# A change to a kernel

A Trainium2 kernel in raw Bass. Each change is traced through the code before it is run; then its result is given, and at the end why.

## The inputs

The reference program's inputs, by name, type and shape:

~~~text
x: float32 [8, 256, 256]
cond_8: float32 [8, 8]
L0_cond_skill_gate: float32 [8, 256, 1024]
L0_cond_skill_up: float32 [8, 256, 1024]
L0_cond_skill_down: float32 [8, 1024, 256]
L0_cond_shared_gate: float32 [256, 1024]
L0_cond_shared_up: float32 [256, 1024]
L0_cond_shared_down: float32 [1024, 256]
L0_attn_in_proj_weight: float32 [768, 256]
L0_attn_in_proj_bias: float32 [768]
L0_attn_out_w: float32 [256, 256]
L0_attn_out_b: float32 [256]
L0_cond2_W_base: float32 [256, 256]
L0_cond2_b_base: float32 [256]
L0_cond2_As: float32 [8, 16, 256]
L0_cond2_Bs: float32 [8, 256, 16]
L0_ffn_Ws1: float32 [256, 1024]
L0_ffn_bs1: float32 [1024]
L0_ffn_Ws2: float32 [512, 256]
L0_ffn_bs2: float32 [256]
L0_ffn_We1: float32 [12, 256, 1536]
L0_ffn_be1: float32 [12, 1536]
L0_ffn_We2: float32 [12, 768, 256]
L0_ffn_be2: float32 [12, 256]
L0_ffn_Wr: float32 [256, 12]
L0_ffn_br: float32 [12]
~~~

## The kernel

This version passes the check below. Parts that the changes do not touch are left out, as marked.

~~~python
from contextlib import ExitStack
import numpy as np
import concourse.bass as bass
from concourse import mybir
F32 = mybir.dt.float32
F32R = mybir.dt.float32r
I32 = mybir.dt.int32
U32 = mybir.dt.uint32
ALU = mybir.AluOpType
ACT = mybir.ActivationFunctionType
AX_X = mybir.AxisListType.X
ds = bass.ds
P = 128
B, S, D = 8, 256, 256
T = B * S
C = D // P
# ... lines 17 to 20 left out
CHUNK = 3 * PIECE
# ... lines 22 to 26 left out
SG = 4
SGP = S // SG
GRP = 16
NG = SGP // GRP
SGT = SGP * B
# ... lines 32 to 35 left out
ES = 256
# ... lines 37 to 39 left out
BLK = 512
# ... lines 41 to 52 left out
S_W, S_ROW, S_N = D, D + 1, D + 2
V_BQ, V_BK, V_OB, V_BB, V_BA, V_BG, V_W = 0, 2, 4, 6, 8, 12, 16
# ... lines 55 to 71 left out
def stage_cond(nc, k):
    with ExitStack() as ctx:
# ... lines 74 to 79 left out
        RING = 4
# ... lines 81 to 103 left out
        x_raw = [sb(f"x_raw{i}", [P, C, S]) for i in range(2)]
# ... lines 105 to 122 left out
        x_in = [sem(f"x_in{i}") for i in range(2)]
# ... lines 124 to 139 left out
        U = ES // P
# ... lines 141 to 143 left out
        def _(sp):
# ... lines 145 to 148 left out
            def first_x(b):
                sp.dma_start(x_raw[b][:, :, :], k.xT[:, :, b * S:(b + 1) * S]).then_inc(x_in[b], 16)
# ... lines 151 to 165 left out
            def next_x(b, half):
                sp.wait_ge(x_lo_ok, b - 1)
                sp.dma_start(x_raw[half][:, :, :], k.xT[:, :, ds(b * S, S)]).then_inc(x_in[half], 16)
            with sp.Fori(0, STEPS - 1) as it:
# ... lines 170 to 175 left out
            sp.dma_start(k.vec_sb[:, :], k.vec).then_inc(par_in, 16)
# ... lines 177 to 184 left out
        def _(pool):
# ... lines 186 to 195 left out
            with pool.Fori(0, NT) as t:
# ... lines 197 to 201 left out
        def _(act):
            act.wait_ge(route, 1)
            act.wait_ge(cond_in, 16)
            act.activation(ex[:, :], cond[:, :], ACT.Exp, bias=neg_top[:, 0:1], accum_out=ex_sum[:, 0:1]).then_inc(exped, 1)
            def weight_heads(slot, raw, landed):
                act.wait_ge(raw_in[raw], landed)
                for i in range(3):
                    act.activation(w_hi[:, slot, i * PIECE:(i + 1) * PIECE],
                                   w_raw[raw][:, i * PIECE:(i + 1) * PIECE], ACT.Copy).then_inc(w_hi_ok, 1)
            def x_heads(half, landed):
                act.wait_ge(x_in[half], landed)
                act.activation(x_hi[half][:, :, :], x_raw[half][:, :, :], ACT.Copy).then_inc(x_hi_ok, 1)
# ... lines 214 to 217 left out
            def step(it, last):
                for q in range(NQ):
                    half, ql = divmod(q, BQ)
                    act.wait_ge(gu_ok, it * NQ + q + 1)
                    act.activation(g_act[q % 2][:, :], ps_g[q % 2][:, :], ACT.Gelu_apprx_tanh).then_inc(gelu_ok, 1)
                    act.wait_ge(hid_ok, it * NQ + q + 3)
                    act.wait_ge(down_ok, it * NQ + q + 1)
                    act.activation(h_hi[q % 2][:, :], hid[q % 2][:, :], ACT.Copy).then_inc(h_hi_ok, 1)
                    n = ql - 1
                    if 0 <= n < XP:
                        if n >= RING:
                            act.wait_ge(down_ok, it * NQ + half * BQ + n + 3)
                        weight_heads(n % RING, n % RING, it * (2 * XP // RING * 16) + 16 * (half * XP // RING + n // RING + 2))
                    if ql == BQ - 2 and not (last and half == 1):
                        x_heads(1 - half, it * 16 + 16 * (1 + half))
            with act.Fori(0, STEPS - 1) as it:
                step(it, False)
            step(STEPS - 1, True)
        @block.vector
        def _(dve):
# ... lines 238 to 251 left out
            then(dve.tensor_tensor(pair_sum[:, :], top[:, 0:1], top[:, 1:2], ALU.add))
# ... lines 253 to 257 left out
            then(dve.tensor_tensor(wk3[:, 1:MLPS], wk1[:, :], wk[:, :], ALU.add))
            def weight_tails(slot, raw, heads):
                for i in range(3):
                    dve.wait_ge(w_hi_ok, heads + i + 1)
                    cols = slice(i * PIECE, (i + 1) * PIECE)
                    dve.tensor_tensor(w_lo[:, slot, cols], w_raw[raw][:, cols], w_hi[:, slot, cols].bitcast(F32),
                                      ALU.subtract).then_inc(w_lo_ok, 1)
            def x_tails(half, b):
                dve.wait_ge(x_hi_ok, b + 1)
                dve.tensor_tensor(x_lo[half][:, :, :], x_raw[half][:, :, :], x_hi[half][:, :, :].bitcast(F32),
# ... lines 268 to 275 left out
            def step(it, last):
                for q in range(NQ):
                    half, ql = divmod(q, BQ)
                    m = ql // COND_PAIRS
                    dve.wait_ge(gelu_ok, it * NQ + q + 1)
                    col = it * (2 * MLPS) + half * MLPS + m
                    w = w_col[:, col:col + 1] if last else w_col[:, ds(col, 1)]
                    dve.scalar_tensor_tensor(hid[q % 2][:, :], ps_u[q % 2][:, :], w, g_act[q % 2][:, :],
                                             ALU.mult, ALU.mult).then_inc(hid_ok, 1)
                    dve.wait_ge(h_hi_ok, it * NQ + q + 1)
                    dve.tensor_tensor(h_lo[q % 2][:, :], hid[q % 2][:, :], h_hi[q % 2][:, :].bitcast(F32),
                                      ALU.subtract).then_inc(h_lo_ok, 1)
                    n = ql - 1
                    if 0 <= n < XP:
                        weight_tails(n % RING, n % RING, it * (6 * XP) + 3 * (COND_PAIRS + half * XP + n))
                    if ql == BQ - 2 and not (last and half == 1):
                        x_tails(1 - half, it * 2 + half + 1)
                    if ql == BQ - 1:
                        b = it * 2 + half
                        dve.wait_ge(down_ok, it * NQ + q + 3)
                        out = k.c_sb[:, b, :, :] if last else k.c_sb[:, ds(b, 1), :, :].rearrange("p o c s -> p (o c) s")
                        dve.tensor_copy(out, ps_d[half][:, :, :]).then_inc(c_ok, 1)
            with dve.Fori(0, STEPS - 1) as it:
                step(it, False)
            step(STEPS - 1, True)
        @block.tensor
        def _(pe):
# ... lines 303 to 339 left out
                        mm = pe.matmul(o, wl, hh, start=False, stop=(ql == BQ - 1 and i == 1), skip_group_check=True)
                mm.then_inc(down_ok, 1)
            gate_up(0, 0)
            pe.wait_ge(ones_in, 16)
            pe.wait_ge(rows_in, 32)
            pe.matmul(ps_w[:, 0:B * MLPS], ident1[0:1, :], w_row[0:1, :], start=True, stop=True).then_inc(w_bc, 1)
            def step(it, last):
                for q in range(NQ):
                    if not (last and q == NQ - 1):
                        gate_up(it, q + 1)
                    down(it, q)
            with pe.Fori(0, STEPS - 1) as it:
                step(it, False)
            step(STEPS - 1, True)
def span(start, n):
    return slice(start, start + n) if isinstance(start, int) else ds(start, n)
def three(pe, o, sh, sl, mh, ml, first, last):
    pe.matmul(o, sh, mh, start=first, stop=False)
    pe.matmul(o, sh, ml, start=False, stop=False)
    return pe.matmul(o, sl, mh, start=False, stop=last)
def stage_attention(nc, k):
    with ExitStack() as ctx:
        def sb(name, shape, dt=F32):
            return ctx.enter_context(nc.sbuf_tensor("b_" + name, shape, dt))
        def ps(name, shape, dt=F32):
            return ctx.enter_context(nc.psum_tensor("b_" + name, shape, dt))
        def sem(name):
            return ctx.enter_context(nc.semaphore("b_" + name))
        ROWS = 32
# ... lines 369 to 374 stand in the diff
        SW = CHUNK // BLK
        w_hi = sb("w_hi", [P, WN], F32R)
        w_lo = sb("w_lo", [P, WN], F32R)
        sh_raw = sb("sh_raw", [P, CHUNK])
        c_hi = sb("c_hi", [P, C, SGT], F32R)
        c_lo = sb("c_lo", [P, C, SGT], F32R)
        x_raw = sb("x_raw", [P, C, B, SGP])
        qq = sb("qq", [P, C, SGT])
        qm = [sb(f"qm{i}", [P, C, 2, P]) for i in range(2)]
        kk = sb("kk", [P, C, SGT])
        v_raw = sb("v_raw", [P, NG, H // 2, 2, HD])
        v_hi = sb("v_hi", [P, NG, H // 2, 2, VW], F32R)
        v_lo = sb("v_lo", [P, NG, H // 2, 2, VW], F32R)
        sm = [sb(f"sm{i}", [P, 4, P]) for i in range(2)]
        sm_hi = [sb(f"sm_hi{i}", [P, 4, P], F32R) for i in range(4)]
        sm_lo = [sb(f"sm_lo{i}", [P, 4, P], F32R) for i in range(4)]
        frame = sb("frame", [P, 2, VW])
        num = sb("num", [P, C, P])
        den = sb("den", [P, C, P])
        rec = sb("rec", [P, C, P])
        an = [sb(f"an{i}", [P, C, P]) for i in range(2)]
        at_hi = sb("at_hi", [P, C, SGT], F32R)
        at_lo = sb("at_lo", [P, C, SGT], F32R)
        o_tmp = [sb(f"o_tmp{i}", [P, SGT]) for i in range(C)]
        ps_a = [ps(f"ps_a{i}", [P, SGT]) for i in range(2)]
        ps_s = [ps(f"ps_s{i}", [P, 4 * P]) for i in range(2)]
        ps_o = [ps(f"ps_o{i}", [VW, NJ, C, P]) for i in range(2)]
        cst_in = sem("cst_in")
        sh_in = sem("sh_in")
        x_in = sem("x_in")
        w_hi_ok = sem("w_hi_ok")
        w_lo_ok = sem("w_lo_ok")
        late_hi_ok = sem("late_hi_ok")
# ... lines 408 to 428 left out
        ahi_ok = sem("ahi_ok")
        alo_ok = sem("alo_ok")
        op_ok = sem("op_ok")
        o_ok = sem("o_ok")
        x2_ok = sem("x2_ok")
        block = ctx.enter_context(nc.Block())
        @block.sync
        def _(sp):
            sp.dma_start(sh_raw[:, :], k.shared_w[0]).then_inc(sh_in, 16)
            sp.dma_start(k.cst[:, :], k.consts).then_inc(cst_in, 16)
            x_v = k.xT.rearrange("p c (b s) -> p c b s", b=B)
            with sp.Fori(0, SG) as it:
                sp.wait_ge(x2_ok, it * 2 + 2)
                for c in range(C):
                    sp.dma_start(x_raw[:, c, :, :], x_v[:, c, :, ds(it * SGP, SGP)]).then_inc(x_in, 16)
            sp.wait_ge(cst_in, 16)
            sp.wait_ge(late_lo_ok, PW + SW)
            sp.dma_start(sh_raw[:, :], k.shared_w[1]).then_inc(sh_in, 16)
        def grouped(ap):
            return ap.rearrange("p b (g s) -> p g b s", g=NG)
        def block_of(it, c):
            return grouped(k.c_sb[:, :, c, span(it * SGP, SGP)])
        def by_group(ap):
            return ap.rearrange("p (g b s) -> p g b s", g=NG, b=B)
        def late_piece(i):
            if i < PW:
                cols = slice(i * BLK, (i + 1) * BLK)
                return k.lora_hi[:, cols], k.lora_lo[:, cols], k.attn_raw[:, W_B + i * BLK:W_B + (i + 1) * BLK]
            j, t = divmod(i - PW, SW)
# ... lines 458 to 463 stand in the diff
            pool.sem_inc(alo_ok, 2)
            pool.wait_ge(zero_ok, 3)
            pool.tensor_scalar(v_lo[:, :, :, :, :].rearrange("p g h o d -> p (g h) (o d)"),
                               frame[:, :, :].rearrange("p o d -> p (o d)").unsqueeze(1).broadcast_to(
                                   [P, NG * H // 2, 2 * VW]), 0.0, None, ALU.mult).then_inc(lo_zero_ok, 1)
            pool.wait_ge(lo_zero_ok, 1)
            def value_tails(it):
                for g in range(NG):
                    pool.wait_ge(v_hi_ok, it * NG + g + 1)
                    for o in range(2):
                        cols = slice(o * HD, (o + 1) * HD)
                        ins = pool.tensor_tensor(v_lo[:, g, :, o, cols], v_raw[:, g, :, o, :],
                                                 v_hi[:, g, :, o, cols].bitcast(F32), ALU.subtract)
                    ins.then_inc(v_lo_ok, 1)
            def attended_tails(it, g):
                pool.wait_ge(ahi_ok, it * NG + g + 1)
# ... lines 480 to 500 stand in the diff
                for c in range(C):
                    act.activation(by_group(c_hi[:, c, :]), block_of(it, c), ACT.Copy).then_inc(c_hi_ok, 1)
            def masked(it, n):
                g, j = divmod(n, NJ)
                head = C_HEADS + 2 * j
                act.activation(qm[n % 2][:, :, 0, :], qq[:, :, g * P:(g + 1) * P], ACT.Copy,
                               scale=k.head_sb[:, head:head + 1]).then_inc(qm_ok[0], 1)
            def queries_keys(it):
                for e in range(C):
                    act.wait_ge(pj_ok, it * 8 + e + 1)
                    act.wait_ge(s_ok, it * NS + 1)
                    act.wait_ge(qm_ok[1], it * NS + 1)
                    act.activation(qq[:, e, :], ps_a[e][:, :], ACT.Relu, bias=k.vec_sb[:, V_BQ + e:V_BQ + e + 1]
                                   ).then_inc(qk_ok, 1)
                act.wait_ge(qk_ok, it * 4 + 2)
                masked(it, 0)
                masked(it, 1)
                for e in range(C):
                    act.wait_ge(pj_ok, it * 8 + e + 3)
                    act.activation(kk[:, e, :], ps_a[e][:, :], ACT.Relu, bias=k.vec_sb[:, V_BK + e:V_BK + e + 1]
                                   ).then_inc(qk_ok, 1)
            def value_heads(it):
                for g in range(NG):
                    act.wait_ge(v_ok, it * NG + g + 1)
                    for o in range(2):
                        ins = act.activation(v_hi[:, g, :, o, o * HD:(o + 1) * HD], v_raw[:, g, :, o, :], ACT.Copy)
                    ins.then_inc(v_hi_ok, 1)
            def numerators(it, g):
                act.wait_ge(pv_ok, it * NS + (g + 1) * NJ + 4)
                act.wait_ge(n_ok, it * NG + g + 1)
                for j in range(NJ):
                    ins = act.activation(num[j * ROWS:(j + 1) * ROWS, :, :],
                                         ps_o[g % 2][0:ROWS, j, :, :], ACT.Copy)
                ins.then_inc(num_ok, 1)
# ... lines 535 to 541 stand in the diff
                    act.activation(sm_hi[n % 4][:, :, :], sm[n % 2][:, :, :], ACT.Copy).then_inc(sm_hi_ok, 1)
                    if n + 2 < NS:
                        act.wait_ge(s_ok, it * NS + n + 2)
                        masked(it, n + 2)
                    if n >= NJ + LAG and (n - LAG) % NJ == 0:
# ... lines 547 to 572 stand in the diff
                act.activation(w_hi[:, cols], k.attn_raw[:, cols], ACT.Copy).then_inc(w_hi_ok, 1)
# ... lines 574 to 582 stand in the diff
            dve.sem_inc(n_ok, 1)
            dve.sem_inc(den_ok, 2)
            dve.sem_inc(x2_ok, 2)
            dve.sem_inc(qm_ok[1], 1)
            mask = k.head_sb[:, C_MASK:C_MASK + P].unsqueeze(1).broadcast_to([P, 4, P])
            def c_tails(it):
                for c in range(C):
                    dve.wait_ge(c_hi_ok, it * 2 + c + 1)
                    dve.tensor_tensor(by_group(c_lo[:, c, :]), block_of(it, c), by_group(c_hi[:, c, :]).bitcast(F32),
                                      ALU.subtract).then_inc(c_lo_ok, 1)
            def masked(it, n):
                g, j = divmod(n, NJ)
                head = C_HEADS + 2 * j + 1
                dve.tensor_scalar(qm[n % 2][:, :, 1, :], qq[:, :, g * P:(g + 1) * P], k.head_sb[:, head:head + 1],
                                  None, ALU.mult).then_inc(qm_ok[1], 1)
            def first_masked(it):
                dve.wait_ge(qk_ok, it * 4 + 2)
                dve.wait_ge(s_ok, it * NS + 1)
                masked(it, 0)
                masked(it, 1)
            def values(it):
                for g in range(NG):
                    dve.wait_ge(pj_ok, it * 8 + g + 5)
                    dve.tensor_tensor(v_raw[:, g, :, :, :].rearrange("p h o d -> p (h o d)"), ps_a[g % 2][:, 0:D],
                                      k.rows_sb[:, R_BV:R_BV + D], ALU.add).then_inc(v_ok, 1)
            def norm(it, g, part):
                if part == 0:
                    dve.wait_ge(pv_ok, it * NS + (g + 1) * NJ + 4)
                if part < 2:
                    for j in (2 * part, 2 * part + 1):
                        ins = dve.tensor_scalar(den[j * ROWS:(j + 1) * ROWS, :, :], ps_o[g % 2][ROWS:VW, j, :, :],
                                                EPS, None, ALU.max)
                    if part == 1:
                        ins.then_inc(den_ok, 1)
                    return
                if part == 2:
                    dve.wait_ge(den_ok, it * NG + g + 3)
                dve.reciprocal(rec[:, part - 2, :], den[:, part - 2, :]).then_inc(rec_ok, 1)
                if part == 3:
                    dve.wait_ge(rec_ok, it * (2 * NG) + 2 * g + 2)
# ... lines 623 to 629 stand in the diff
                    dve.tensor_tensor(sm[n % 2][:, :, :], ps_s[n % 2][:, :].rearrange("p (h t) -> p h t", h=4), mask,
                                      ALU.mult).then_inc(m_ok, 1)
                    if n + 2 < NS:
# ... lines 633 to 657 stand in the diff
                dve.memset(frame[:, o, ROWS + o * HD:ROWS + (o + 1) * HD], 1.0).then_inc(zero_ok, 1)
            c_tails(0)
            for i in range(WN // BLK):
                cols = slice(i * BLK, (i + 1) * BLK)
                dve.wait_ge(w_hi_ok, i + 1)
                dve.tensor_tensor(w_lo[:, cols], k.attn_raw[:, cols], w_hi[:, cols].bitcast(F32), ALU.subtract
                                  ).then_inc(w_lo_ok, 1)
            first_masked(0)
            dve.wait_ge(zero_ok, 3)
            dve.tensor_copy(v_hi[:, :, :, :, :].rearrange("p g h o d -> p (g h) (o d)"),
# ... lines 668 to 676 stand in the diff
            pe.sem_inc(pv_ok, 4)
            pe.sem_inc(o_ok, 2)
            pe.sem_inc(num_ok, 2)
            def query_key(it, n):
                e, base = n % 2, (n // 2) * D
                if n < 2:
                    if not (isinstance(it, int) and it == 0):
                        pe.wait_ge(o_ok, it * 2 + n - 1)
                else:
                    pe.wait_ge(qk_ok, it * 4 + n - 1)
                for c in range(C):
                    cols = slice(c * 3 * D + base + e * P, c * 3 * D + base + (e + 1) * P)
                    mm = three(pe, ps_a[n % 2][:, :], w_hi[:, cols], w_lo[:, cols], c_hi[:, c, :], c_lo[:, c, :],
                               c == 0, c == C - 1)
                mm.then_inc(pj_ok, 1)
            def value(it, g):
                if g < 2:
                    pe.wait_ge(qk_ok, it * 4 + g + 3)
                else:
                    pe.wait_ge(v_ok, it * NG + g - 1)
                tok = slice(g * P, (g + 1) * P)
                for c in range(C):
                    cols = slice(c * 3 * D + 2 * D, (c + 1) * 3 * D)
                    mm = three(pe, ps_a[g % 2][:, 0:D], c_hi[:, c, tok], c_lo[:, c, tok], w_hi[:, cols], w_lo[:, cols],
                               c == 0, c == C - 1)
                mm.then_inc(pj_ok, 1)
            def scores(it, n):
                g, j = divmod(n, NJ)
                tok = slice(g * P, (g + 1) * P)
                if n == 0:
                    pe.wait_ge(qk_ok, it * 4 + 4)
                pe.wait_ge(qm_ok[0], it * NS + n + 1)
                pe.wait_ge(qm_ok[1], it * NS + n + 2)
                pe.wait_ge(m_ok, it * NS + n + 1)
                for e in range(C):
                    mm = pe.matmul(ps_s[n % 2][:, e * 2 * P:(e + 1) * 2 * P], kk[:, e, tok], qm[n % 2][:, e, :, :],
                                   start=True, stop=True)
                mm.then_inc(s_ok, 1)
            def pv(it, n):
                g, j = divmod(n, NJ)
                if j == 0:
                    pe.wait_ge(num_ok, it * NG + g + 1)
                    pe.wait_ge(den_ok, it * NG + g + 1)
                    pe.wait_ge(v_lo_ok, it * NG + g + 1)
                pe.wait_ge(sm_lo_ok, it * NS + n + 3)
                for e in range(C):
                    for o in range(2):
                        s, pair = 2 * e + o, e * (H // 4) + j
                        out = ps_o[g % 2][:, j, e, :]
                        vh, vl = v_hi[:, g, pair, o, :], v_lo[:, g, pair, o, :]
                        pe.matmul(out, vh, sm_hi[n % 4][:, s, :], start=(j % 2 == 0 and s == 0), stop=False,
                                  skip_group_check=True)
                        pe.matmul(out, vh, sm_lo[n % 4][:, s, :], start=False, stop=False, skip_group_check=True)
                        mm = pe.matmul(out, vl, sm_hi[n % 4][:, s, :], start=False, stop=(o == 1),
                                       skip_group_check=True)
                mm.then_inc(pv_ok, 1)
            def output(it, last):
                pe.wait_ge(alo_ok, it * NG + NG + 2)
                for e in range(C):
                    if not last:
                        pe.wait_ge(v_ok, it * NG + NG + NG - 1 + e)
                    for c in range(C):
                        cols = slice(W_O + c * D + e * P, W_O + c * D + (e + 1) * P)
# ... lines 740 to 750 stand in the diff
                pv(it, NS - 3)
                if not last:
                    query_key(it + 1, 1)
                pv(it, NS - 2)
                pv(it, NS - 1)
                if not last:
                    query_key(it + 1, 2)
                    query_key(it + 1, 3)
# ... lines 759 to 765 stand in the diff
                query_key(0, n)
            for g in range(NG):
# ... lines 768 to 776 stand in the diff
            return ctx.enter_context(nc.sbuf_tensor("c_" + name, shape, dt))
        def ps(name, shape, dt=F32):
            return ctx.enter_context(nc.psum_tensor("c_" + name, shape, dt))
        def sem(name):
            return ctx.enter_context(nc.semaphore("c_" + name))
        A0, L0 = W_A - W_B, W_L - W_B
        U = BLK // P
        router = sb("router", [P, C, E])
        lora_raw = sb("lora_raw", [P, B])
        lora_w = sb("lora_w", [P, B])
        x_hi = sb("x_hi", [P, C, T], F32R)
        x_lo = sb("x_lo", [P, C, T], F32R)
        ha = sb("ha", [P, BLK])
        ha_hi = sb("ha_hi", [P, BLK], F32R)
        ha_lo = sb("ha_lo", [P, BLK], F32R)
        y = sb("y", [P, C, BLK])
        logit = sb("logit", [P, U, E])
        lt = sb("lt", [P, U, E])
        top = sb("top", [P, U, 8])
        top_i = sb("top_i", [P, U, 8], U32)
        idx = sb("idx", [P, U, 2])
        ps_h = ps("ps_h", [P, BLK])
        ps_y = [ps(f"ps_y{i}", [P, BLK]) for i in range(C)]
        ps_l = ps("ps_l", [P, U, E])
        ps_t = [ps(f"ps_t{i}", [P, 2, D]) for i in range(2)]
        par_in = sem("par_in")
        lw_ok = sem("lw_ok")
        x_hi_ok = sem("x_hi_ok")
        x_lo_ok = sem("x_lo_ok")
# ... lines 806 to 821 left out
        def _(sp):
            sp.dma_start(lora_raw[:, :], k.lora_w).then_inc(par_in, 16)
            sp.dma_start(router[:, :, :], k.router).then_inc(par_in, 16)
        def cols_of(it):
            return span(it * BLK, BLK)
        def x2_of(it, c):
            return k.x2[:, c, it * 2:it * 2 + 2, :].rearrange("p b s -> p (b s)")
        @block.gpsimd
        def _(pool):
            pool.sem_inc(y_lo_ok, 2)
            with pool.Fori(0, NB) as it:
# ... lines 833 to 838 left out
        def _(act):
# ... lines 840 to 845 left out
            def outputs(it):
                for o in range(C):
                    act.wait_ge(ym_ok, it * 2 + o + 1)
                    act.wait_ge(y_lo_ok, it * 2 + o + 1)
                    act.activation(y[:, o, :], ps_y[o][:, :], ACT.Identity, bias=k.vec_sb[:, V_BB + o:V_BB + o + 1]
                                   ).then_inc(y_ok, 1)
                for o in range(C):
                    act.wait_ge(y_ok, it * 2 + o + 1)
                    act.activation(k.y_hi[:, o, span(it * BLK, BLK)], y[:, o, :], ACT.Copy).then_inc(y_hi_ok, 1)
            def second_copy(it):
                for i in range(2):
                    act.wait_ge(yn_ok, it * 2 + i + 3)
                    tiles = span(it * U + 2 * i, 2)
# ... lines 859 to 863 left out
            with act.Fori(0, NB - 1) as it:
# ... lines 865 to 870 left out
        def _(dve):
# ... lines 872 to 879 left out
            def hidden(it):
                dve.wait_ge(h_ok, it + 1)
                for b in range(2):
                    cols = slice(b * S, (b + 1) * S)
                    dve.tensor_scalar(ha[:, cols], ps_h[:, cols], lora_w[:, span(it * 2 + b, 1)], None, ALU.mult
# ... lines 885 to 887 left out
            def turned(it):
                for i in range(2):
                    dve.wait_ge(t_ok, it * 2 + i + 1)
                    dve.tensor_copy(k.y_nat[0][:, span(it * U + 2 * i, 2), 0:D], ps_t[i][:, :, :]).then_inc(yn_ok, 1)
            def choices(it):
                tiles = span(it * U, U)
                dve.wait_ge(lm_ok, it + 1)
                dve.tensor_tensor(logit[:, :, :], ps_l[:, :, :],
                                  k.rows_sb[:, R_BR:R_BR + E].unsqueeze(1).broadcast_to([P, U, E]), ALU.add
# ... lines 897 to 924 left out
            with dve.Fori(0, NB - 1) as it:
# ... lines 926 to 929 left out
        def _(pe):
# ... lines 931 to 969 left out
            with pe.Fori(0, NB - 1) as it:
# ... lines 971 to 974 left out
def stage_route(nc, k):
    with ExitStack() as ctx:
# ... lines 977 to 982 left out
        NI = HS // P
        U = BLK // P
        ITP = 2
        cst, vec, rows, one_hot = k.cst, k.vec_sb, k.rows_sb, k.one_hot
# ... lines 987 to 1004 left out
        x_raw = sb("x_raw", [P, C, BLK])
# ... lines 1006 to 1013 left out
        ps_a = [ps(f"ps_a{i}", [P, BLK]) for i in range(2)]
# ... lines 1015 to 1017 left out
        x_in = sem("x_in")
# ... lines 1019 to 1035 left out
        def _(sp):
            out_v = k.out[0:T, :].rearrange("(t p) d -> p t d", p=P)
            def load(it):
                for c in range(C):
                    sp.dma_start(x_raw[:, c, :], k.x2[:, c, span(it * 2, 2), :].rearrange("p b s -> p (b s)")
                                 ).then_inc(x_in, 16)
            def store(it):
                for i in range(2):
                    sp.wait_ge(base_ok, it * 2 + i + 3)
                    sp.dma_start(out_v[:, span(it * U + 2 * i, 2), :], base[i][:, :, :]).then_inc(base_out[i], 16)
# ... lines 1046 to 1048 left out
            with sp.Fori(0, NB - 1) as it:
# ... lines 1050 to 1056 left out
        def _(pool):
# ... lines 1058 to 1064 left out
        def _(act):
            act.activation(ex[:, :], k.dif[:, :], ACT.Exp).then_inc(exped, 1)
            with act.Fori(0, NB) as it:
                for i in range(NI):
                    act.wait_ge(ag_ok, it * NI + i + 1)
                    act.activation(g_act[i % 2][:, :], ps_g[i % 2][:, :], ACT.Gelu, bias=vec[:, V_BG + i:V_BG + i + 1]
# ... lines 1071 to 1075 left out
        def _(dve):
# ... lines 1077 to 1083 left out
            dve.tensor_tensor(both[:, :, :], one_hot[0][:, :, :], one_hot[1][:, :, :], ALU.add).then_inc(both_ok, 1)
            dve.wait_ge(exped, 1)
            then(dve.tensor_scalar(ex1[:, :], ex[:, :], 1.0, None, ALU.add))
# ... lines 1087 to 1093 left out
            then(dve.tensor_tensor_scan(inc[:, :, :].rearrange("p e t -> p (e t)"), cst[:, C_SEG:C_SEG + TT * E],
                                        tot[:, :, :].rearrange("p e t -> p (e t)"), 0.0, ALU.mult, ALU.add))
# ... lines 1096 to 1098 left out
            then(dve.tensor_reduce(tiles[:, :], more[:, :, :], AX_X, ALU.add))
            then(dve.tensor_tensor_scan(tend[:, :], cst[:, C_ONE:C_ONE + E], tiles[:, :], 0.0, ALU.mult, ALU.add))
            then(dve.tensor_tensor(tbeg[:, :], tend[:, :], tiles[:, :], ALU.subtract))
            then(dve.tensor_scalar(sbase[:, :], tbeg[:, :], float(ES), None, ALU.mult))
            then(dve.tensor_tensor(slot[:, :, :], ps_r[0][:, :, :], exc[:, :, :].rearrange("p e t -> p t e"), ALU.add))
            then(dve.tensor_tensor(slot2[:, :, :], slot[:, :, :], sbase[:, :].unsqueeze(1).broadcast_to([P, TT, E]), ALU.add))
# ... lines 1105 to 1107 left out
            for j in range(2):
                ins = dve.tensor_reduce(posf[j][:, :], mine[j][:, :, :], AX_X, ALU.add)
# ... lines 1110 to 1114 left out
            then(dve.tensor_reduce(npast[:, :], past[:, :, :], AX_X, ALU.add))
            then(dve.tensor_scalar(k.tile_e[:, :], npast[:, :], float(E - 1), None, ALU.min))
            with dve.Fori(0, NB) as it:
                for i in range(NI):
                    dve.wait_ge(gelu_ok, it * NI + i + 1)
                    dve.scalar_tensor_tensor(hid[i % 2][:, :], ps_a[i % 2][:, :], vec[:, V_BA + i:V_BA + i + 1],
                                             g_act[i % 2][:, :], ALU.add, ALU.mult).then_inc(hid_ok, 1)
# ... lines 1122 to 1125 left out
                for i in range(2):
                    dve.wait_ge(base_out[i], it * 16 + 16)
                    dve.tensor_tensor(base[i][:, :, :], ps_o[i][:, :, :],
                                      rows[:, R_BS2:R_BS2 + D].unsqueeze(1).broadcast_to([P, 2, D]), ALU.add
                                      ).then_inc(base_ok, 1)
        @block.tensor
        def _(pe):
            pe.sem_inc(down_ok, 2)
            def act_gate(it, i):
                j, t = divmod(i, ITP)
                pe.wait_ge(hid_ok, it * NI + i + 1)
                tok = span((it + i // NI) * BLK, BLK)
                i, j = i % NI, j % (NI // ITP)
                for dst, off in ((ps_a[i % 2], 0), (ps_g[i % 2], PIECE)):
# ... lines 1140 to 1146 left out
            def down(it, i):
# ... lines 1148 to 1151 left out
                for u in range(U):
# ... lines 1153 to 1155 left out
                    last = i == NI - 1
                    pe.matmul(o, hh, wh, start=False, stop=False, skip_group_check=True)
                    pe.matmul(o, hh, wl, start=False, stop=False, skip_group_check=True)
                    mm = pe.matmul(o, hl, wh, start=False, stop=last, skip_group_check=True)
                mm.then_inc(down_ok, 1)
            def residual(it):
                pe.wait_ge(x_in, it * 32 + 32)
                pe.wait_ge(base_ok, it * 2 + 2)
                for u in range(U):
                    for c in range(C):
                        mm = pe.matmul(ps_o[u // 2][:, u % 2, c * P:(c + 1) * P], x_raw[:, c, u * P:(u + 1) * P],
                                       cst[:, C_ID:C_ID + P], start=(u % 2 == 0 and c == 0), stop=False,
                                       skip_group_check=True)
                mm.then_inc(res_ok, 1)
# ... lines 1170 to 1175 left out
            def step(it, last):
                for i in range(NI):
                    if not (last and i == NI - 1):
                        act_gate(it, i + 1)
                    if i == 0:
                        residual(it)
                    down(it, i)
            with pe.Fori(0, NB - 1) as it:
                step(it, False)
            step(NB - 1, True)
def stage_experts(nc, k):
    with ExitStack() as ctx:
# ... lines 1188 to 1194 left out
        RING = 2 * NP
        NQ = 2 * NP
        STEPS = NT // 2
        U = ES // P
        assert NT == 2 * STEPS + 1
# ... lines 1200 to 1205 left out
        x_raw = [sb(f"x_raw{i}", [P, U, S_N]) for i in range(2)]
# ... lines 1207 to 1216 left out
        ps_a = [ps(f"ps_a{i}", [P, 2, ES]) for i in range(2)]
# ... lines 1218 to 1222 left out
        x_in = [sem(f"x_in{i}") for i in range(2)]
# ... lines 1224 to 1243 left out
        def peeled(engine, pair):
            for q in range(NP):
                pair(0, q)
            with engine.Fori(0, STEPS - 1) as it:
# ... lines 1248 to 1251 left out
        def is_last(it, q, tiles=1):
# ... lines 1253 to 1256 left out
        def _(sp):
            def tile(it, half):
                t = it * 2 + half
                tt = span(t, 1)
                e = sp.value_load(k.tile_e[0:1, tt], min_val=0, max_val=E - 1)
                sp.wait_ge(meta_ok, t + 1)
                sp.dma_start(x_raw[half][:, :, :], x_v[:, tt, :, :].rearrange("p o u d -> p (o u) d")
                             ).then_inc(x_in[half], 16)
# ... lines 1265 to 1269 left out
            with sp.Fori(0, STEPS) as it:
# ... lines 1271 to 1274 left out
        def _(pool):
# ... lines 1276 to 1278 left out
            def bias(it, half):
                e = pool.value_load(k.tile_e[0:1, span(it * 2 + half, 1)], min_val=0, max_val=E - 1)
                pool.dma_start(b2[half % 2][:, :], k.be2[ds(e, 1), :].broadcast_to([P, D])
                               ).then_inc(b_in[half % 2], 16)
            def may_take(it, half):
                pool.wait_ge(x_in[half % 2], it * 16 + 16 * (1 + half // 2))
                pool.wait_ge(t_ok, it * 2 + half + 3)
            def take(it, half):
                b = half % 2
                pool.tensor_copy(wgt[b][:, :].unsqueeze(2), x_raw[b][:, :, S_W:S_ROW])
                pool.tensor_copy(row[b][:, :].unsqueeze(2), x_raw[b][:, :, S_ROW:S_N].bitcast(U32)
# ... lines 1290 to 1301 left out
            def add(it, half):
                b = half % 2
                for u in range(U):
                    pool.indirect_dma_start(out=k.out, out_offset=bass.IndirectOffsetOnAxis(ap=row[b][:, u:u + 1], axis=0),
                                            in_=yo[b][:, u, :], in_offset=None, compute_op=ALU.add).then_inc(added, 16)
# ... lines 1307 to 1313 left out
            def pair(it, q):
# ... lines 1315 to 1325 left out
                if j == 0:
                    weighted_bias(it, half)
                    if not is_last(it, q):
                        if not is_first(it, q):
                            pool.wait_ge(b2w_ok, it * 2 + half)
                        bias(it, half + 1)
                if j == 1 and not is_first(it, q):
                    add(it, half - 1)
# ... lines 1334 to 1337 left out
            bias(0, 0)
# ... lines 1339 to 1344 left out
            add(STEPS, 0)
            pool.wait_ge(added, NT * 32)
        @block.scalar
        def _(act):
# ... lines 1349 to 1356 left out
            def pair(it, q):
# ... lines 1358 to 1360 left out
                for i in range(2):
                    act.activation(g_act[q % 2][:, i, :], ps_g[q % 2][:, i, :], ACT.Gelu,
                                   bias=b1[:, q % RING, 2 + i:3 + i]).then_inc(gelu_ok, 1)
# ... lines 1364 to 1379 left out
        def _(dve):
# ... lines 1381 to 1394 left out
            def copy_out(it, half):
# ... lines 1396 to 1399 left out
                for u in range(U):
                    ins = dve.scalar_tensor_tensor(yo[b][:, u, :], ps_o[b][:, u, :], wgt[b][:, u:u + 1], b2w[b][:, u, :],
                                                   ALU.mult, ALU.add)
                ins.then_inc(yo_ok, 1)
            def pair(it, q):
                half, j = divmod(q, NP)
                dve.wait_ge(a_ok, it * NQ + q + 1)
                for i in range(2):
                    dve.wait_ge(gelu_ok, it * (2 * NQ) + 2 * q + i + 1)
                    dve.scalar_tensor_tensor(hid[q % 2][:, i, :], ps_a[q % 2][:, i, :], b1[:, q % RING, i:i + 1],
                                             g_act[q % 2][:, i, :], ALU.add, ALU.mult).then_inc(hid_ok, 1)
# ... lines 1411 to 1426 left out
        def _(pe):
            pe.sem_inc(t_ok, 2)
            pe.sem_inc(down_ok, 2)
            def turn(it, half):
                pe.wait_ge(x_in[half % 2], it * 16 + 16 * (1 + half // 2))
                pe.wait_ge(x_lo_ok, it * 2 + half + 1)
                for u in range(U):
                    for c in range(C):
                        mm = pe.transpose(ps_t[:, c, u * P:(u + 1) * P], x_raw[half % 2][:, u, c * P:(c + 1) * P], ident)
                mm.then_inc(t_ok, 1)
            def gate_up(it, q):
# ... lines 1438 to 1443 left out
                for dst, off, ok in ((ps_g[q % 2], PIECE, g_ok), (ps_a[q % 2], 0, a_ok)):
# ... lines 1445 to 1477 left out
def program(nc, ins, out):
# ... lines 1479 to 1482 left out
    with ExitStack() as ctx:
# ... lines 1484 to 1487 left out
        with ExitStack() as inner:
            def sb(name, shape, dt=F32):
                return inner.enter_context(nc.sbuf_tensor(name, shape, dt))
            k.vec_sb = sb("vec_sb", [P, V_W])
# ... lines 1492 to 1496 left out
            k.x2 = sb("x2", [P, C, B, S])
# ... lines 1498 to 1574 left out
~~~

## The check

Each version is built for the chip and then run in the instruction-level simulator with its race detector on. The run must end, and the outputs must be finite and agree with the reference within bounds. A version can fail by a data race, a semaphore race, a deadlock, NaN or inf, wrong values, a read of memory that it has not written, or a refusal by the build. The simulator fills memory that was never written with NaN and refuses most reads of bytes that still belong to an earlier tile.

## Change 1, to the kernel above

~~~diff
--- before.py
+++ after.py
@@ -369,6 +369,7 @@
         NJ = P // ROWS
         NS = NG * NJ
         LAG = 3
+        assert SG > 2
         WN = W_B
         VW = 2 * ROWS
         PW = (W_W - W_B) // BLK
@@ -458,6 +459,11 @@
             cols = slice(t * BLK, (t + 1) * BLK)
             return k.sh_hi[:, j, cols], k.sh_lo[:, j, cols], sh_raw[:, cols]
         LATE = PW + 2 * SW
+        def blocks(engine, step):
+            step(0, None, False)
+            with engine.Fori(1, SG - 1) as it:
+                step(it, it - 1, False)
+            step(SG - 1, SG - 2, True)
         @block.gpsimd
         def _(pool):
             pool.sem_inc(sm_lo_ok, 2)
@@ -480,21 +486,22 @@
                 cols = slice(g * P, (g + 1) * P)
                 pool.tensor_tensor(at_lo[:, :, cols], an[g % 2][:, :, :], at_hi[:, :, cols].bitcast(F32), ALU.subtract
                                    ).then_inc(alo_ok, 1)
-            def step(it, last):
+            def step(it, before, last):
                 for n in range(NS):
                     pool.wait_ge(sm_hi_ok, it * NS + n + 1)
                     pool.tensor_tensor(sm_lo[n % 4][:, :, :], sm[n % 2][:, :, :], sm_hi[n % 4][:, :, :].bitcast(F32),
                                        ALU.subtract).then_inc(sm_lo_ok, 1)
+                    if n == 3 and before is not None:
+                        attended_tails(before, NG - 1)
                     if n >= 2 * NJ + LAG and (n - LAG) % NJ == 0:
                         attended_tails(it, (n - LAG) // NJ - 2)
                 attended_tails(it, NG - 2)
-                attended_tails(it, NG - 1)
-                if not last:
+                if last:
+                    attended_tails(it, NG - 1)
+                else:
                     value_tails(it + 1)
             value_tails(0)
-            with pool.Fori(0, SG - 1) as it:
-                step(it, False)
-            step(SG - 1, True)
+            blocks(pool, step)
         @block.scalar
         def _(act):
             def c_heads(it):
@@ -535,7 +542,13 @@
             def attended_heads(it, g):
                 act.wait_ge(n_ok, it * NG + g + 2)
                 act.activation(at_hi[:, :, g * P:(g + 1) * P], an[g % 2][:, :, :], ACT.Copy).then_inc(ahi_ok, 1)
-            def step(it, last):
+            def output(it):
+                for e in range(C):
+                    act.wait_ge(op_ok, it * 2 + e + 1)
+                    act.wait_ge(x2_ok, it * 2 + e + 1)
+                    act.activation(o_tmp[e][:, :], ps_a[e][:, :], ACT.Identity, bias=k.vec_sb[:, V_OB + e:V_OB + e + 1]
+                                   ).then_inc(o_ok, 1)
+            def step(it, before, last):
                 for n in range(NS):
                     act.wait_ge(m_ok, it * NS + n + 3)
                     act.wait_ge(pv_ok, it * NS + n + 1)
@@ -547,26 +560,30 @@
                         if n >= 2 * NJ + LAG:
                             attended_heads(it, (n - LAG) // NJ - 2)
                         numerators(it, (n - LAG) // NJ - 1)
-                    if not last and n == 1:
+                    if n == 0 and before is not None:
+                        numerators(before, NG - 1)
+                    if n == 3 and before is not None:
+                        attended_heads(before, NG - 1)
+                    if n == 7 and before is not None:
+                        output(before)
+                    if not last and n == 4:
                         act.wait_ge(pj_ok, it * 8 + 8)
                         c_heads(it + 1)
-                    if last and n < LATE:
-                        if n in (PW, PW + SW):
-                            act.wait_ge(sh_in, 16 * ((n - PW) // SW + 1))
-                        hi, _, raw = late_piece(n)
+                    if last and n >= NS - LATE:
+                        i = n - (NS - LATE)
+                        if i in (PW, PW + SW):
+                            act.wait_ge(sh_in, 16 * ((i - PW) // SW + 1))
+                        hi, _, raw = late_piece(i)
                         act.activation(hi, raw, ACT.Copy).then_inc(late_hi_ok, 1)
                 if not last:
                     queries_keys(it + 1)
                 attended_heads(it, NG - 2)
-                numerators(it, NG - 1)
-                attended_heads(it, NG - 1)
-                if not last:
+                if last:
+                    numerators(it, NG - 1)
+                    attended_heads(it, NG - 1)
+                    output(it)
+                else:
                     value_heads(it + 1)
-                for e in range(C):
-                    act.wait_ge(op_ok, it * 2 + e + 1)
-                    act.wait_ge(x2_ok, it * 2 + e + 1)
-                    act.activation(o_tmp[e][:, :], ps_a[e][:, :], ACT.Identity, bias=k.vec_sb[:, V_OB + e:V_OB + e + 1]
-                                   ).then_inc(o_ok, 1)
             c_heads(0)
             for i in range(WN // BLK):
                 cols = slice(i * BLK, (i + 1) * BLK)
@@ -574,9 +591,7 @@
             queries_keys(0)
             act.wait_ge(ones_ok, 1)
             value_heads(0)
-            with act.Fori(0, SG - 1) as it:
-                step(it, False)
-            step(SG - 1, True)
+            blocks(act, step)
         @block.vector
         def _(dve):
             dve.sem_inc(m_ok, 2)
@@ -623,7 +638,13 @@
                     dve.wait_ge(num_ok, it * NG + g + 3)
                     dve.wait_ge(alo_ok, it * NG + g + 1)
                     dve.tensor_tensor(an[g % 2][:, :, :], num[:, :, :], rec[:, :, :], ALU.mult).then_inc(n_ok, 1)
-            def step(it, last):
+            def residual(it):
+                dve.wait_ge(x_in, it * 32 + 32)
+                for e in range(C):
+                    dve.wait_ge(o_ok, it * 2 + e + 3)
+                    dve.tensor_tensor(grouped(k.x2[:, e, :, span(it * SGP, SGP)]), by_group(o_tmp[e][:, :]),
+                                      grouped(x_raw[:, e, :, :]), ALU.add).then_inc(x2_ok, 1)
+            def step(it, before, last):
                 for n in range(NS):
                     dve.wait_ge(s_ok, it * NS + n + 2)
                     dve.wait_ge(sm_lo_ok, it * NS + n + 1)
@@ -633,25 +654,26 @@
                         masked(it, n + 2)
                     if n >= NJ + LAG:
                         norm(it, *divmod(n - NJ - LAG, 4))
-                    if not last and n == 3:
+                    if n < 4 and before is not None:
+                        norm(before, NG - 1, n)
+                    if n == 8 and before is not None:
+                        residual(before)
+                    if not last and n == 5:
                         c_tails(it + 1)
-                    if last and n < LATE:
-                        dve.wait_ge(late_hi_ok, n + 1)
-                        hi, lo, raw = late_piece(n)
+                    if last and n >= NS - LATE:
+                        i = n - (NS - LATE)
+                        dve.wait_ge(late_hi_ok, i + 1)
+                        hi, lo, raw = late_piece(i)
                         dve.tensor_tensor(lo, raw, hi.bitcast(F32), ALU.subtract).then_inc(late_lo_ok, 1)
                 for m in range(NS - NJ - LAG, NS - 4):
                     norm(it, *divmod(m, 4))
-                if not last:
+                if last:
+                    for part in range(4):
+                        norm(it, NG - 1, part)
+                    residual(it)
+                else:
                     first_masked(it + 1)
-                for part in range(4):
-                    norm(it, NG - 1, part)
-                if not last:
                     values(it + 1)
-                dve.wait_ge(x_in, it * 32 + 32)
-                for e in range(C):
-                    dve.wait_ge(o_ok, it * 2 + e + 3)
-                    dve.tensor_tensor(grouped(k.x2[:, e, :, span(it * SGP, SGP)]), by_group(o_tmp[e][:, :]),
-                                      grouped(x_raw[:, e, :, :]), ALU.add).then_inc(x2_ok, 1)
             dve.memset(frame[:, :, :], 0.0).then_inc(zero_ok, 1)
             dve.wait_ge(zero_ok, 1)
             for o in range(2):
@@ -668,9 +690,7 @@
                             frame[:, :, :].rearrange("p o d -> p (o d)").unsqueeze(1).broadcast_to(
                                 [P, NG * H // 2, 2 * VW])).then_inc(ones_ok, 1)
             values(0)
-            with dve.Fori(0, SG - 1) as it:
-                step(it, False)
-            step(SG - 1, True)
+            blocks(dve, step)
         @block.tensor
         def _(pe):
             pe.sem_inc(s_ok, 1)
@@ -740,11 +760,13 @@
                         mm = three(pe, ps_a[e][:, :], w_hi[:, cols], w_lo[:, cols], at_hi[:, c, :], at_lo[:, c, :],
                                    c == 0, c == C - 1)
                     mm.then_inc(op_ok, 1)
-            def step(it, last):
+            def step(it, before, last):
                 for n in range(NS):
                     scores(it, n)
                     if n >= LAG:
                         pv(it, n - LAG)
+                    if n == 6 and before is not None:
+                        output(before, False)
                 if not last:
                     pe.wait_ge(c_lo_ok, it * 2 + 4)
                     query_key(it + 1, 0)
@@ -759,7 +781,8 @@
                 if not last:
                     for g in range(NG):
                         value(it + 1, g)
-                output(it, last)
+                else:
+                    output(it, True)
             pe.wait_ge(c_lo_ok, 2)
             for n in range(4):
                 pe.wait_ge(w_lo_ok, 2 + n // 2)
@@ -768,9 +791,7 @@
                 value(0, g)
             pe.wait_ge(ones_ok, 1)
             pe.wait_ge(w_lo_ok, WN // BLK)
-            with pe.Fori(0, SG - 1) as it:
-                step(it, False)
-            step(SG - 1, True)
+            blocks(pe, step)
 def stage_lora(nc, k):
     with ExitStack() as ctx:
         def sb(name, shape, dt=F32):
~~~

### Trace

1. Hunks, in the diff's order.
 - Setup: `assert SG > 2`, and `blocks`, which runs step(0,None,False), `Fori(1, SG - 1)`, then step(3,2,True).
 - Pool: `attended_tails(before, 3)` moves to n==3 of the next step (an[1], at_hi, at_lo, alo_ok).
 - ACT: `output` becomes a function, run at n==7 of the next step (ps_a, o_tmp, o_ok). `numerators(before,3)` goes to n==0, `attended_heads(before,3)` to n==3, `c_heads` from n==1 to n==4. Late pieces use i=n-(16-LATE).
 - DVE: `norm(before,3,n)` at n<4, `residual(before)` at n==8, `c_tails` from n==3 to n==5, late pieces shifted.
 - PE: `output(before, False)` at n==6, after pv(it,3). Only the last step keeps `output(it, True)` at its end.

2. Sizes and loop. SG=4, NG=4, NJ=4, NS=16, LAG=3. `Fori(1, 3)` gives it=1,2 with before=0,1, and the last call is (3,2). So every block 0..2 is finished once by its successor, and block 3 by the `last` branches. `span` accepts an int or an expression, and `b - 1` already appears in a wait value. In step 0, `before is None` skips every deferred part.

3. The pv and num chain at the step boundary, it=1. ACT n==0 `numerators(0,3)` waits pv_ok 0+16+4=20. The initial 4 plus 16 pv of block 0 gives 20, and PE issues them before scores(1,0). It also waits n_ok 4: the initial 1 plus norms g=0..2, which DVE completes in the `range(9, 12)` tail of step 0. It increments num_ok to 2+4=6.
 DVE n==0 `norm(0,3,0)` waits pv_ok 20. Part 3 at n==3 waits num_ok 0+3+3=6 and alo_ok 0+3+1=4, which is 2 plus tails g=0,1, done in Pool's step 0 at n=11 and 15. Both are met.

4. Can pv of the new block overwrite ps_o[1] early? pv(1,4) is the first to write it, at PE n==7, and waits `num_ok, it * NG + g + 1` = 6 and den_ok 6. Those are numerators(0,3) and den(0,3), with initial 2 each. The bank is protected. ACT reads partitions 0:32 and DVE 32:64, which are different quadrants; the Trainium skill's page on PSUM lets different quadrants of one bank be accessed at once.

5. num, den, rec and an. numerators(1,0) at ACT n==7 waits n_ok 5, which is norm(0,3,3) at DVE n==3. DVE calls norms in the same order as earlier, so rec_ok and den_ok counts keep their meaning. norm(1,1,3) rewrites an[1] under alo_ok 4+1+1=6, which is tails(0,3).

6. at_hi and at_lo are single buffers, and their reader now runs a step later. Can `attended_heads(1,0)` at ACT n==11 overwrite columns that output(0) still reads? ACT at n==7 waited op_ok 2, the increment on the last matmul of each half, so all reads by output(0) have finished. Pool's at_lo write waits ahi_ok 5, incremented by that later ACT instruction. The chain covers Pool as well.

7. PE `output(0, False)` at n==6 of step 1 waits alo_ok 0+4+2=6 (tails(0,3) at Pool n==3) and v_ok 7 then 8, meaning values(1) g=2 has left ps_a[0] and g=3 ps_a[1]. Those counts arrive at the end of DVE's step 0.
 The next writer of ps_a is query_key(2,0), waiting o_ok 4-1=3, which is 2 plus output(0) e=0; query_key(2,1) waits 4. In step 0, query_key(1,0) waits only 1, but PE has already issued pv(0,12), which waited v_lo_ok 4, and that follows v_hi_ok and v_ok of all four values(0).

8. The final `output(3, True)` has no v_ok wait. Its ps_a was last read by ACT's output(2) at n==7 of step 3. It waits alo_ok 18, so tails(3,3), so ahi_ok 16, so attended_heads(3,3), issued after output(2) on ACT; ACT is strict FIFO per the Trainium skill's TensorE page. In addition, DVE n==8 waited the o_ok of output(2) before norm(3,3,3), whose n_ok attended_heads(3,3) waits for. That closes it by semaphores.

9. Circular waits, n by n, in a middle step. ACT n==3 waits for DVE n==3's norm part 3, which needs ACT n==0. DVE n==3 needs scores(3), fed by masked(it,3) from ACT n==1. Pool n==3 increments sm_lo_ok before it waits ahi_ok. PE n==6 needs Pool n==3. ACT n==7 needs PE n==6; its own m_ok(7) comes from DVE n==7, which needs scores(7), issued after output. DVE n==8 needs ACT n==7. DVE n==5 needs ACT n==4, which waits pj_ok it*8+8 (PE's previous step) and pv(it,0), at PE n==3. Every arrow points to an earlier position.

10. End of a non-last step. DVE tail norms need numerators(it,2) at ACT n==15, which needs pv(it,11) at PE n==14 and norm(it,1,3) at DVE n==14. Then `queries_keys`, `first_masked`, `attended_heads(it,2)`, `value_heads`, `values` and `value_tails` proceed. None needs g=3's norm now. Could values(it+1) overwrite v_raw or v_hi in use? PE issues value(it+1) after pv(it,15) and after v_lo_ok, and its pj_ok gates `values`; matmuls complete in program order by the same page. The buffers are free.

11. c_hi and c_lo: the c_heads(it+1) write follows pj_ok it*8+8, so all block-it readers on PE are done. c_tails waits c_hi_ok; PE waits c_lo_ok it*2+4. Later n is harmless.

12. o_tmp, x_raw and x2. Output(1) waits x2_ok 3 and 4, initial 2 plus residual(0). sp's load for it=3 waits x2_ok 8, now met only at DVE n==8 of step 3. After that, sp waits late_lo_ok PW+SW and issues shared_w[1]. Does ACT wait on that DMA too early? The wait is at i=PW+SW, which is n=16-SW. CHUNK's constant is left out, but SW=3·PIECE/512, and two hidden tiles over C=2 make PIECE 512, so n=13. ACT blocked there leaves DVE free through n==12, residual at n==8 included, and the tail of piece PW+SW-1 at n==12. With the former n<LATE placement this would be tighter; the shift fits.
 DVE n==15 waits ACT n==15's piece, which follows attended_heads(3,1) (norm at DVE n==14) and numerators(3,2). No cycle appears. LATE itself is not fully printed; earlier it also had to fit within 16 steps.

13. New operands: none; the same instructions and shapes on the same engines, with no new tile. `output` is defined in ACT before `step`, `residual` likewise in DVE.

14. Weighing: counts meet exactly at the first, middle and last steps. The riskiest new access is the later read of at_hi and at_lo by output(before), closed by `act.wait_ge(op_ok, it * 2 + e + 1)` at n==7, ahead of the rewrite at n==11. Remaining doubt is the unseen constants and a register loop starting at 1. A pass is forecast.

Verdict before the run: it passes the check (chance of passing: 88 in 100).

### Result

The version passed the check.

## Why change 1 passed

A near version deadlocked:

~~~text
DeadlockException: Deadlock detected!
simulate(): machine quiescent with 19 timeline(s) still parked — deadlock:
  core 0 I-3835: parked on SemWait { wait: SyncWait { sync_type: semaphore, id: 149, ant_name: Some("b_sm_hi_ok"), wait_mode: sem_ge_imm, wait_value: Some(55), wait_reg: None }, receive_overhead_ns: 35 }
  core 0 I-4332: parked on SemWait { wait: SyncWait { sync_type: semaphore, id: 129, ant_name: Some("b_sh_in"), wait_mode: sem_ge_imm, wait_value: Some(32), wait_reg: None }, receive_overhead_ns: 8 }
[cut]
~~~

From that version to this one:

~~~diff
--- before.py
+++ after.py
@@ -570,8 +570,9 @@
                         act.wait_ge(pj_ok, it * 8 + 8)
                         c_heads(it + 1)
-                    if last and n < LATE:
-                        if n in (PW, PW + SW):
-                            act.wait_ge(sh_in, 16 * ((n - PW) // SW + 1))
-                        hi, _, raw = late_piece(n)
+                    if last and n >= NS - LATE:
+                        i = n - (NS - LATE)
+                        if i in (PW, PW + SW):
+                            act.wait_ge(sh_in, 16 * ((i - PW) // SW + 1))
+                        hi, _, raw = late_piece(i)
                         act.activation(hi, raw, ACT.Copy).then_inc(late_hi_ok, 1)
                 if not last:
@@ -660,7 +661,8 @@
                     if not last and n == 5:
                         c_tails(it + 1)
-                    if last and n < LATE:
-                        dve.wait_ge(late_hi_ok, n + 1)
-                        hi, lo, raw = late_piece(n)
+                    if last and n >= NS - LATE:
+                        i = n - (NS - LATE)
+                        dve.wait_ge(late_hi_ok, i + 1)
+                        hi, lo, raw = late_piece(i)
                         dve.tensor_tensor(lo, raw, hi.bitcast(F32), ALU.subtract).then_inc(late_lo_ok, 1)
                 for m in range(NS - NJ - LAG, NS - 4):
~~~

The riskiest place is the last step's `act.wait_ge(sh_in, ...)`. Its second load is issued by sp only after `sp.wait_ge(x2_ok, it * 2 + 2)`, which is 8 at it=3, and `sp.wait_ge(late_lo_ok, PW + SW)`. With 2 initial counts, x2_ok reaches 8 at residual(2). The change moves that to DVE n==8 of step 3, behind ACT's output(2) at n==7.

In the near version ACT met the wait at n == PW + SW. The message shows `b_sh_in` parked at 32 and `b_sm_hi_ok` at 55 = 48 + 6 + 1. With no initial sm_hi_ok count, ACT had done the `sm_hi` copy of n==5 but not that of n==6, so PW + SW is likely 5. ACT at n==5 waits for sp, sp for residual(2), DVE for output(2), and ACT itself owes that at n==7: a cycle. The message does not name engines; I-4332 is likely ACT and I-3835 likely Pool.

Here `if last and n >= NS - LATE:` puts the wait at n = 16 - SW, 13 if SW is 3, after output(2), residual(2) and the fifth late tail at n==12. In the kernel before the change, output(2) and residual(2) ran at the end of step 2. The rule, that an in-order engine must not wait on something its own later instruction feeds, comes from the code and the message.

On a chip. No chip run of this version is shown, and a pass in the simulator leaves that open.

The trace in hindsight. Step 12 decided it: it follows `sh_in` through sp to x2_ok 8 and places the ACT wait after n==7 and n==8. Its words "With the former n<LATE placement this would be tighter" are false: the near version deadlocked, because ACT would wait before its own output(2). The recounts of pv_ok 20, num_ok 6, alo_ok 6 and 18, and n_ok 5 hold.

Step 12's PIECE 512 rested on a left-out line and a guess; the message's 55 supports PW + SW = 5 but does not print SW. The pass settles, for the simulator, step 14's doubt about the unseen constants and the loop starting at 1.

To carry over. When deferred work moves into the next step, look for peeled last-step waits on a DMA whose issuing queue first waits for that work, and check that each engine reaches its deferred part before such a wait.
